# A change to a kernel

A Trainium2 kernel in raw Bass. Each change is traced through the code before it is run; then its result is given, and at the end why.

## The inputs

From the reference program:

~~~python
kernel_name = 'mk_adaln_d1_jaxref_r4_e501ff'
_drawn_inputs = setup_inputs
def setup_inputs(seed: int=0):
    np.random.seed(seed)
    _w = jnp.asarray
    def _L0_attn_setup():
        import jax, jax.numpy as jnp
        import numpy as np
        N_HEAD = 16
        key = jax.random.key(seed)
        k1, k2, k3 = jax.random.split(key, 3)
        B, T, C = (4, 512, 512)
        x = jax.random.normal(k1, (B, T, C), dtype=jnp.float32)
        W_attn = jax.random.normal(k2, (3 * C, C), dtype=jnp.float32) * 0.02
        W_proj = jax.random.normal(k3, (C, C), dtype=jnp.float32) * 0.02
        return {'x': x, 'W_attn': W_attn, 'W_proj': W_proj}
    _L0_attn_in = _L0_attn_setup()
    def _L0_ffn_setup():
        import jax, jax.numpy as jnp
        import numpy as np
        B, P = (32, 64)
        DIMS = [512, 1024, 1024, 512]
        key = jax.random.key(seed)
        ks = jax.random.split(key, 7)
        def lin(k, fan_out, fan_in):
            s = 1.0 / np.sqrt(fan_in)
            return jax.random.uniform(k, (fan_out, fan_in), jnp.float32, -s, s)
        return {'classifier_input': jax.random.normal(ks[0], (B, P, DIMS[0]), jnp.float32), 'W1': lin(ks[1], DIMS[1], DIMS[0]), 'b1': jax.random.uniform(ks[2], (DIMS[1],), jnp.float32, -0.02, 0.02), 'W2': lin(ks[3], DIMS[2], DIMS[1]), 'b2': jax.random.uniform(ks[4], (DIMS[2],), jnp.float32, -0.02, 0.02), 'W3': lin(ks[5], DIMS[3], DIMS[2]), 'b3': jax.random.uniform(ks[6], (DIMS[3],), jnp.float32, -0.02, 0.02)}
    _L0_ffn_in = _L0_ffn_setup()
    _L0_c = _w((lambda *s: np.random.randn(*s).astype(np.float32) * 0.05)(8, 512))
    _L0_wmod = _w((lambda *s: np.random.randn(*s).astype(np.float32) * 0.05)(512, 6 * 512) * 512 ** (-0.5))
    _d = {'L0_attn_x': _L0_attn_in['x'], 'L0_attn_W_attn': _L0_attn_in['W_attn'], 'L0_attn_W_proj': _L0_attn_in['W_proj'], 'L0_ffn_W1': _L0_ffn_in['W1'], 'L0_ffn_b1': _L0_ffn_in['b1'], 'L0_ffn_W2': _L0_ffn_in['W2'], 'L0_ffn_b2': _L0_ffn_in['b2'], 'L0_ffn_W3': _L0_ffn_in['W3'], 'L0_ffn_b3': _L0_ffn_in['b3'], 'L0_c': _L0_c, 'L0_wmod': _L0_wmod}
    _x0 = _d['L0_attn_x']
    _d['L0_attn_x'] = jax.random.normal(jax.random.fold_in(jax.random.key(seed), 1), (8, 512, 512), dtype=_x0.dtype)
    del _x0
    return _d
def setup_inputs(seed=0):
    import zlib
    import numpy as np
    out = dict(_drawn_inputs(seed))
    spreads = {}
    factors = {'L0_attn_W_attn': 8.0,
     'L0_attn_W_proj': 8.0,
     'L0_ffn_W1': 10.56,
     'L0_ffn_b1': 64.0,
     'L0_ffn_b2': 64.0,
     'L0_ffn_b3': 63.723,
     'L0_ffn_W2': 2.973}
    for name, (base, spread) in spreads.items():
        noise = np.random.default_rng([zlib.crc32(name.encode()), seed]).standard_normal(out[name].shape)
        drawn = base * np.exp(spread * noise) if base else spread * noise
        out[name] = jnp.asarray(drawn.astype(out[name].dtype))
    for name, factor in factors.items():
        out[name] = (out[name] * factor).astype(out[name].dtype)
    return out
~~~

## The kernel

This version passes the check below. Parts that the changes do not touch are left out, as marked.

~~~python
from contextlib import ExitStack
import concourse.bass as bass
from concourse import mybir
F32 = mybir.dt.float32
F32R = mybir.dt.float32r
F16 = mybir.dt.float16
BF16 = mybir.dt.bfloat16
ALU = mybir.AluOpType
ACT = mybir.ActivationFunctionType
AX = mybir.AxisListType
P = 128
B, T, C = 8, 512, 512
H, D = 16, 32
F = 1024
NC_ = C // P
# ... lines 16 to 18 left out
GROUPS = H // 4
UNITS = 5
SOFTMAX_SCALE = float(D) ** -0.5
P_SHIFT = 12 * 0.6931471805599453
MASKED = -1e30
EPS = 1e-5
GATE_FLOOR = 0.25
VW = 3 * D + 1
TERMS = ((0, 0), (0, 1), (1, 0))
def f32(ap):
    return ap.bitcast(F32)
# ... lines 30 to 32 left out
class Memory:
    def __init__(self, nc, ctx):
        self.nc, self.ctx = nc, ctx
    def sb(self, name, shape, dt=F32):
        return self.ctx.enter_context(self.nc.sbuf_tensor(name, shape, dt))
    def banks(self, name, n):
        return [self.ctx.enter_context(self.nc.psum_tensor(f"{name}{i}", [P, 512], F32)) for i in range(n)]
    def sem(self, name):
        return self.ctx.enter_context(self.nc.semaphore(name))
def build(nc, x, wqkv_t, wproj_t, w1_t, b1_c, w2_t, b2_c, w3_t, b3, c_t, wmod, attn_dram, gate_dram, out):
    with ExitStack() as ctx:
        mem = Memory(nc, ctx)
        ident = mem.sb("ident", [P, P])
# ... lines 46 to 57 stand in the diff
            w1 = mmem.sb("w1", [P, 2, NC_, F], F32R)
            w2 = mmem.sb("w2", [P, 2, NF, F], F32R)
# ... lines 60 to 168 stand in the diff
          (4, 0, 2, 0), (4, 1, 2, 256))
LO_ON_POOL = (0, 1, 3, 4)
LO_ON_DVE = (2,)
def diagonals(bank, u, by_key):
    first = {t: col if by_key else col + P * t for u2, _, t, col in (BY_KEY if by_key else BY_QUERY) if u2 == u}
    if u in (0, 2):
        at = list(first.values())[0]
        return bank[:, at:at + P]
    if u == 4:
        at = 0 if by_key else P
        return bank[:].rearrange("p (h n) -> p h n", h=2)[:, :, at:at + P]
    at = min(first.values())
# ... lines 181 to 183 left out
TURN, QK, V = "turn", "qk", "v"
# ... lines 185 to 202 left out
CARRIED = [[item for item, at in zip(SEQUENCE[sum(PER_SLOT):], CARRIED_AT) if at == u] for u in range(UNITS)]
assert sum(PER_SLOT) + len(CARRIED_AT) == len(SEQUENCE)
def last_item(item):
    return item[0] == TURN or item[-1] == (NC_ - 1 if item[0] == QK else 1)
def unit_of(item):
    return item if item[0] == TURN else item[:-1]
# ... lines 209 to 215 stand in the diff
    var_eps = mem.sb("var_eps", [P, NT])
    rstd = mem.sb("rstd", [P, NT])
    minus_half = mem.sb("minus_half", [P, NT])
    mod_now = mem.sb("mod_now", [P, 2 * NC_])
# ... lines 220 to 230 stand in the diff
    o_rcp = mem.sb("o_rcp", [P, 2, NT, 2, 1])
# ... lines 232 to 237 stand in the diff
    lin_done, lin_act, lin_taken, h_low = (mem.sem(n) for n in ("lin_done", "lin_act", "lin_taken", "h_low"))
    v_mid_ready, v_split = (mem.sem(n) for n in ("v_mid_ready", "v_split"))
    stack_in = [mem.sem(f"stack_in{g}") for g in range(GROUPS)]
    score_done, score_taken, max_hi, turn_done, turn_taken = (
        mem.sem(n) for n in ("score_done", "score_taken", "max_hi", "turn_done", "turn_taken"))
    max_in = [mem.sem(f"max_in{p}") for p in range(PAIRS)]
    key_done, prob_ready, lo_dve, lo_pool, pv_done, o_taken, o_scaled, consts, ones_ready = (
        mem.sem(n) for n in ("key_done", "prob_ready", "lo_dve", "lo_pool", "pv_done", "o_taken", "o_scaled",
                             "consts", "ones_ready"))
    o_out = [mem.sem(f"o_out{g}") for g in range(2)]
# ... lines 248 to 256 stand in the diff
        return V_UNITS * n + NT * g + t
    def v_before(g, t):
        place = ORDER.index((V, g, t))
        return max([NT * o[1] + o[2] + 1 for i, o in enumerate(ORDER[:place]) if o[0] == V and (place - i) % 2 == 0],
# ... lines 261 to 274 left out
    def before_first():
        return [item for p in range(NEXT_FROM, PAIRS) for step in WORK[p] for item in step]
# ... lines 277 to 285 left out
    with nc.Block() as block:
        @block.sync
        def _(sp):
            def load_x(n):
                for t in range(NT):
                    sp.dma_start(xt[:, t, :], x[n, t * P:(t + 1) * P, :]).then_inc(x_in[t], 16)
            def load_stack(n, g):
                sp.wait_ge(lin_taken, LIN_CREDITS + lin_no(n, (QK, 2 * g + 1)) + 1)
                for block_row, (q_part, k_part) in enumerate(((0, 0), (1, 0), (0, 1))):
# ... lines 295 to 301 stand in the diff
                    load_stack(n, item[1] // 2)
# ... lines 303 to 311 stand in the diff
                for u in range(UNITS):
                    for n, item in work(b, p, u, more):
                        after_item(n, item)
                    done = behind(b, p, 4, first)
                    if u == 1 and done and done[1] % 2:
                        g = done[1] // 2
                        wait_apart(sp, o_scaled, SCALED_CREDITS + PAIRS * done[0] + done[1] + 1, (o_out[0], 16))
                        cols = slice(g * P, (g + 1) * P)
                        sp.dma_start(attn_dram[done[0], :, cols].rearrange("(t p) n -> p t n", p=P),
                                     o[:, g % 2]).then_inc(o_out[g % 2], 16)
# ... lines 322 to 342 stand in the diff
                    pool.wait_ge(lin_taken, LIN_CREDITS + lin_no(n, item) + 1)
                    nc.gpsimd.tensor_tensor(h[:, 1, c, :], full[:, c % 2, :], f32(h[:, 0, c, :]), ALU.subtract)\
                        .then_inc(h_low, 1)
                if item[0] != V or not last_item(item):
                    return
                g, t = item[1:3]
                hs = slice(g * H // 2, (g + 1) * H // 2)
                rest = full[:, ORDER.index((V, g, t)) % 2, 0:C // 2].rearrange("p (h d) -> p h d", d=D)
                pool.wait_ge(v_mid_ready, v_no(n, g, t) + 1)
                nc.gpsimd.tensor_tensor(v[:, t, hs, 0:D], rest, v[:, t, hs, 2 * D:3 * D], ALU.subtract)\
# ... lines 353 to 358 stand in the diff
                    if key and u in LO_ON_POOL:
                        pool.wait_ge(prob_ready, KEY_CREDITS + unit_no(*key, u) + 1)
                        nc.gpsimd.tensor_tensor(prob_lo[:, key[1] % 2, u, :], prob[:, u, :],
                                                prob_hi[:, key[1] % 2, u, :], ALU.subtract).then_inc(lo_pool, 1)
                    done = behind(b, p, 4, first)
                    if u == 0 and done:
                        n, q = done
                        pool.wait_ge(o_taken, O_CREDITS + H * n + 2 * q + 2)
                        g = q // 2
                        if q % 2 == 0:
                            pool.wait_ge(o_out[g % 2], 16 + 16 * (GROUPS // 2 * n + g // 2))
# ... lines 370 to 376 left out
                        inverse_deviation(b + 1)
# ... lines 378 to 383 stand in the diff
            def modulate(n, c):
                if c == 0:
                    act.wait_ge(mod_ready, n + 1)
                if c < 2:
                    act.wait_ge(v_split, V_CREDITS - 1 + c + V_UNITS * n)
                if c >= 2:
                    act.wait_ge(h_low, NC_ * n + c - 1)
                nc.scalar.activation(full[:, c % 2, :], lin_bank_of((TURN, c))[:], ACT.Identity,
                                     scale=mod_now[:, NC_ + c:NC_ + c + 1], bias=mod_now[:, c:c + 1])\
# ... lines 393 to 403 left out
            def after_item(n, item, very_first=False):
                if not last_item(item):
                    return
                unit = unit_of(item)
                if item[0] == QK and item[1] % 2 == 0 and not (very_first and item[1] < 4):
                    g = item[1] // 2
                    act.wait_ge(stack_in[(g - 2) % GROUPS], 16 * STACK_DMAS * (n + 1 if g >= 2 else n))
                act.wait_ge(lin_done, lin_no(n, unit) + 1)
                if item[0] == TURN:
                    modulate(n, item[1])
                elif item[0] == QK:
# ... lines 415 to 422 stand in the diff
                    if key:
                        n, q = key
                        bank = key_bank[(UNITS * q + u) % 2]
                        act.wait_ge(key_done, unit_no(n, q, u) + 1)
                        if u == 0:
                            act.wait_ge(pv_done, PV_CREDITS + H * n + 2 * (q - 2) + 2)
                        nc.scalar.activation(prob_hi[:, q % 2, u, :], bank[:], ACT.Exp, scale=SOFTMAX_SCALE,
                                             bias=P_SHIFT)
                        if u in LO_ON_DVE:
                            act.wait_ge(lo_dve, len(LO_ON_DVE) * (PAIRS * n + q) + LO_ON_DVE.index(u) + 1)
                        else:
                            act.wait_ge(lo_pool, len(LO_ON_POOL) * (PAIRS * n + q) + LO_ON_POOL.index(u) + 1)
                        nc.scalar.activation(prob[:, u, :], bank[:], ACT.Exp, scale=SOFTMAX_SCALE, bias=P_SHIFT)\
                            .then_inc(prob_ready, 1)
                    turned = behind(b, p, 1, first)
                    if u == 2 and turned:
# ... lines 439 to 445 stand in the diff
            over_batches(act, slot)
        @block.vector
        def _(dve):
            dve.sem_inc(lin_taken, LIN_CREDITS)
            dve.sem_inc(v_split, V_CREDITS)
# ... lines 451 to 459 left out
                    nc.vector.bn_aggr(mean_var[:, t, :], stats[:, t, :]).then_inc(aggr_done, 1)
# ... lines 461 to 466 stand in the diff
                for t in tiles:
                    nc.vector.tensor_scalar(xt[:, t, :], xt[:, t, :], mean_var[:, t, 0:1], rstd[:, t:t + 1],
                                            ALU.subtract, ALU.mult).then_inc(x_norm, 1)
            def h_high(n, c):
                nc.vector.tensor_scalar(h[:, 0, c, :], lin_bank_of((TURN, c))[:], mod_now[:, NC_ + c:NC_ + c + 1],
                                        mod_now[:, c:c + 1], ALU.mult, ALU.add).then_inc(lin_taken, 1)
            def qk_lo(f):
                nc.vector.tensor_tensor(qk_parts[:, f // 2 % 2, f % 2, 1, :], lin_bank_of((QK, f))[:],
                                        f32(qk_parts[:, f // 2 % 2, f % 2, 0, :]), ALU.subtract).then_inc(lin_taken, 1)
            def heads(ap):
                return ap.rearrange("p (h d) -> p h d", d=D)
            def v_rest(n, g, t):
# ... lines 479 to 483 left out
                nc.vector.tensor_tensor(rest, heads(lin_bank_of((V, g, t))[:, 0:C // 2]), v[:, t, hs, D:2 * D],
                                        ALU.subtract).then_inc(lin_taken, 1)
            def after_item(n, item):
                if not last_item(item):
                    return
                if item[0] == TURN:
                    dve.wait_ge(lin_act, lin_no(n, item) + 1)
                    h_high(n, item[1])
                    return
                dve.wait_ge(lin_act, lin_no(n, unit_of(item)) + 1)
                if item[0] == QK:
# ... lines 495 to 505 stand in the diff
                    dve.wait_ge(o_scaled, PAIRS * n + q + 1)
                parts = o_bank[:, 0:NT * VW].rearrange("p (t w) -> p t w", t=NT)
                nc.vector.tensor_reduce(o_sum[:, q % 2, :, hh, :],
                                        parts[:, :, 0:3 * D].rearrange("p t (k d) -> p t d k", k=3),
                                        axis=AX.X, op=ALU.add)
# ... lines 511 to 516 stand in the diff
                        dve.wait_ge(turn_done, PAIRS * n + q + 1)
# ... lines 518 to 521 left out
                        nc.vector.scalar_tensor_tensor(
                            out=max_rows[:, 1, :], in0=turn_bank[0:2 * NT, 0:P], scalar=-1.0,
                            in1=f32(max_rows[:, 0, :]), op0=ALU.mult, op1=ALU.subtract).then_inc(turn_taken, 1)
# ... lines 525 to 527 left out
                    if p < PAIRS:
                        bank = score_bank[(UNITS * p + u) % 2]
# ... lines 530 to 539 left out
                    if key and u in LO_ON_DVE:
                        dve.wait_ge(prob_ready, KEY_CREDITS + unit_no(*key, u) + 1)
                        nc.vector.tensor_tensor(prob_lo[:, key[1] % 2, u, :], prob[:, u, :],
                                                prob_hi[:, key[1] % 2, u, :], ALU.subtract).then_inc(lo_dve, 1)
                    for n, item in work(b, p, u, more):
                        after_item(n, item)
                    if more and (p, u) in STATS_AT:
# ... lines 547 to 552 stand in the diff
        @block.tensor
        def _(pe):
            def turn(n, c):
                if c == 0:
                    pe.wait_ge(x_norm, NT * (n + 1))
                bank = lin_bank_of((TURN, c))
                for t in range(NT):
                    mm = nc.tensor.transpose(bank[:, t * P:(t + 1) * P], xt[:, t, c * P:(c + 1) * P], ident[:])
                return mm
# ... lines 562 to 574 stand in the diff
                                              wqkv[:, wl, c, at:at + C // 2],
                                              start=(c == 0 and k == 0), stop=(c == NC_ - 1 and k == 2))
                return mm
            def do_item(n, item):
                if item[0] == TURN or item[-1] == 0:
                    place = ORDER.index(unit_of(item))
                    pe.wait_ge(lin_taken, lin_no(n, unit_of(item)) + 1)
                if item[0] == TURN:
                    mm = turn(n, item[1])
# ... lines 584 to 596 stand in the diff
                    pe.wait_ge(score_taken, unit_no(b, p, u) + 1)
                    nc.tensor.matmul(diagonals(bank, u, False), ident_bf[:], mask_for(mask_qk, u),
                                     start=True, stop=False, skip_group_check=True)
                if key:
                    bank = key_bank[(UNITS * key[1] + u) % 2]
                    pe.wait_ge(prob_ready, unit_no(*key, u) + 1)
                    nc.tensor.matmul(diagonals(bank, u, True), ident_bf[:], mask_for(mask_kq, u),
                                     start=True, stop=False, skip_group_check=True)
            def scores_by_query(b, p, u):
                bank = score_bank[(UNITS * p + u) % 2]
                if u == 0:
# ... lines 608 to 615 stand in the diff
                bank = key_bank[(UNITS * p + u) % 2]
                if u == 0:
# ... lines 618 to 625 stand in the diff
                head = 2 * p + hh
                if hh == 0:
                    pe.wait_ge(lo_dve, len(LO_ON_DVE) * (PAIRS * b + p + 2))
                    pe.wait_ge(lo_pool, len(LO_ON_POOL) * (PAIRS * b + p + 2))
                    if p % (PAIRS // 2) == 0:
                        pe.wait_ge(v_split, V_CREDITS + V_UNITS * b + NT * (p // (PAIRS // 2) + 1))
                pe.wait_ge(o_taken, O_CREDITS + H * b + head)
                place = {t: (u, col) for u, h2, t, col in BY_KEY if h2 == hh}
                for i in range(NT):
                    for j in range(i + 1):
                        u, col = place[j]
                        at = col + P * (i - j)
                        for part, low in ((prob_hi, 0), (prob_lo, D)):
                            mm = nc.tensor.matmul(o_bank[:, i * VW + low:(i + 1) * VW], part[:, p % 2, u, at:at + P],
                                                  v[:, j, head, low:VW], start=(j == 0 and part is prob_hi),
# ... lines 641 to 647 stand in the diff
                        scores_by_query(b, p, u)
                    if key:
                        scores_by_key(*key, u)
                    turned = behind(b, p, 1, first)
# ... lines 652 to 664 left out
CH = 256
CT = CH // P
# ... lines 667 to 671 left out
def mlp(nc, mem, x, attn_dram, gate_dram, weights, b1_c, b2_c, b3, ident, mod_cols, out):
    (_, wproj), (_, w1), (_, w2), (_, w3) = weights
# ... lines 674 to 679 left out
    at = mem.sb("attn_tiles", [P, CT, C])
# ... lines 681 to 700 left out
    w_hi, w_split = mem.sem("mlp_w_hi"), mem.sem("mlp_w_split")
# ... lines 702 to 709 left out
     rstd_ready, x_norm, mod_ready, out_step, out_ready, consts) = (mem.sem(n) for n in (
         "f_done", "f_act", "f_hi", "f_split", "t_done", "t_act", "t_taken", "gate_step", "x2_ready",
         "mlp_stats_done", "mlp_aggr_done", "mlp_var_ready", "mlp_rstd_ready", "mlp_x_norm", "mlp_mod_ready",
         "out_step", "out_ready", "mlp_consts"))
# ... lines 714 to 727 left out
        for half in range(HALVES):
# ... lines 729 to 732 left out
        for half in range(HALVES):
# ... lines 734 to 740 left out
    with nc.Block() as block:
        @block.sync
        def _(sp):
            def load_gate(tile, b, which, sem):
                sp.dma_start(tile[:], gate_dram[b:b + 1, which * C:(which + 1) * C].to_broadcast([P, C])
                             if isinstance(b, int) else
                             gate_dram[bass.ds(b, 1), which * C:(which + 1) * C].to_broadcast([P, C])).then_inc(sem, 16)
            def load_attn(b, half):
                sp.dma_start(at[:], tiles(attn_dram, b, half)).then_inc(at_in, 16)
            def load_x(b, half):
                sp.dma_start(xt[:, half], tiles(x, b, half)).then_inc(res_in[half], 16)
            held = (out_done[0], 16)
            load_attn(0, 0)
            for i, (src, _, c) in enumerate(strips):
                over = strip_at[i] + src.shape[1] - RING_WORDS
                if over > 0:
                    sp.wait_ge(w_split, sum(a < over for a in strip_at))
                sp.dma_start(strip(i), src[c * P:(c + 1) * P, :]).then_inc(strip_in[i % 8], 16)
                if i == PROJ_READY - 1:
                    load_x(0, 0)
                    load_gate(ga, 0, 0, ga_in)
                    sp.dma_start(b1_cols[:], b1_c).then_inc(const_in, 16)
                if i == W1_READY + 3:
                    sp.wait_ge(f_done, rows_no(0, NC_))
                    load_attn(0, 1)
                if i == W1_READY + 1:
                    load_gate(gb, 0, 1, gb_in)
                    sp.dma_start(b2_cols[:], b2_c).then_inc(const_in, 16)
                    sp.dma_start(b3_rows[:], b3.to_broadcast([P, C])).then_inc(const_in, 16)
            def chunk(k, b, half, more):
                nb, nh = following(b, half)
                if more:
                    if not (k_is_first(k)):
                        wait_apart(sp, f_done, rows_no(k, NC_), held)
                        load_attn(nb, nh)
                    wait_apart(sp, out_done[nh], 16 * (b + half + 1), held)
                    load_x(nb, nh)
                    if nh == 0:
                        wait_apart(sp, t_taken, T_CREDITS + proj_no(k, CT), held)
                        load_gate(ga, nb, 0, ga_in)
                if more and nh == 0:
                    sp.wait_ge(out_ready, CT * (k + 1))
                    load_gate(gb, nb, 1, gb_in)
            over_chunks(sp, chunk)
        @block.gpsimd
        def _(pool):
            nc.gpsimd.memset(minus_half[:], -0.5).then_inc(consts, 1)
            pool.wait_ge(consts, 1)
            def inverse_deviation(k):
                pool.wait_ge(var_ready, k + 1)
                nc.gpsimd.tensor_tensor(rstd[:], var_eps[:], minus_half[:], ALU.pow).then_inc(rstd_ready, 1)
            inverse_deviation(0)
            def chunk(k, b, half, more):
                if more:
                    inverse_deviation(k + 1)
            over_chunks(pool, chunk)
        @block.scalar
        def _(act):
# ... lines 799 to 804 left out
            def modulate(k, b, c):
# ... lines 806 to 809 left out
                nc.scalar.activation(full[:, c % 2, :], fbank[c % 4][:, 0:CH], ACT.Identity,
                                     scale=mod_now[:, NC_ + c:NC_ + c + 1], bias=mod_now[:, c:c + 1])\
                    .then_inc(f_act, 1)
            def hidden(k, layer, f):
                act.wait_ge(f_done, layer_no(k, layer, f) + 1)
                act.wait_ge(f_split, layer_no(k, layer, f) + 1)
                bias = (b1_cols, b2_cols)[layer - 1]
# ... lines 817 to 851 left out
        def _(dve):
# ... lines 853 to 1028 left out
    attn_dram = nc.dram_tensor("attn_dram", (B, T, C), F32, kind="Internal").ap()
    gate_dram = nc.dram_tensor("gate_dram", (B, 2 * C), F32, kind="Internal").ap()
    out = nc.dram_tensor("out", (B, T, C), F32, kind="ExternalOutput").ap()
    build(nc, attn_dram=attn_dram, gate_dram=gate_dram, out=out, **ins)
    result = run_bass_kernel_spmd(nc, [arrays], core_ids=[0])
    return result.results[0]["out"]
~~~

## The check

Each version is built for the chip and then run in the instruction-level simulator with its race detector on. The run must end, and the outputs must be finite and agree with the reference within bounds. A version can fail by a data race, a semaphore race, a deadlock, NaN or inf, wrong values, a read of memory that it has not written, or a refusal by the build. The simulator fills memory that was never written with NaN and refuses most reads of bytes that still belong to an earlier tile.

## Change 1, to the kernel above

~~~diff
--- before.py
+++ after.py
@@ -46,12 +46,7 @@
         mod_cols = mem.sb("mod_cols", [P, 2, 2 * NC_, B])
         with ExitStack() as attention_ctx:
             amem = Memory(nc, attention_ctx)
-            wqkv = amem.sb("wqkv", [P, 2, NC_, 3 * C], F32R)
-            mask_qk = amem.sb("mask_qk", [P, P], BF16)
-            mask_kq = amem.sb("mask_kq", [P, P], BF16)
-            ident_bf = amem.sb("ident_bf", [P, P], BF16)
-            setup(nc, ident, mod_cols, wqkv, mask_qk, mask_kq, ident_bf, wqkv_t, c_t, wmod, gate_dram)
-            attention(nc, amem, x, wqkv, ident, mask_qk, mask_kq, ident_bf, mod_cols, attn_dram)
+            attention(nc, amem, x, wqkv_t, c_t, wmod, ident, mod_cols, attn_dram, gate_dram)
         with ExitStack() as mlp_ctx:
             mmem = Memory(nc, mlp_ctx)
             wproj = mmem.sb("wproj", [P, 2, NC_, C], F32R)
@@ -60,109 +55,10 @@
             w3 = mmem.sb("w3", [P, 2, NF, C], F32R)
             weights = ((wproj_t, wproj), (w1_t, w1), (w2_t, w2), (w3_t, w3))
             mlp(nc, mmem, x, attn_dram, gate_dram, weights, b1_c, b2_c, b3, ident, mod_cols, out)
-def setup(nc, ident, mod_cols, wqkv, mask_qk, mask_kq, ident_bf, wqkv_t, c_t, wmod, gate_dram):
-    SIX = 6 * C
-    GATES = (2, 5)
-    with ExitStack() as ctx:
-        mem = Memory(nc, ctx)
-        raw = mem.sb("wqkv_raw", [P, NC_, 3 * C])
-        wm = mem.sb("wmod_sb", [P, NC_, SIX])
-        cc = mem.sb("c_sb", [P, NC_, B])
-        silu = mem.sb("silu", [P, NC_, B])
-        rows = mem.sb("mod_rows", [B, SIX])
-        flip = mem.sb("gate_abs", [B, 2, C])
-        sign = mem.sb("gate_sign", [B, 2, C])
-        gates = mem.sb("gates", [B, 2, C])
-        psum = mem.banks("mod_psum", 7)
-        c_in, gates_out = mem.sem("c_in"), mem.sem("gates_out")
-        raw_in = [mem.sem(f"raw_in{c}") for c in range(NC_)]
-        wm_in = [mem.sem(f"wm_in{c}") for c in range(NC_)]
-        pool_step, exp_done, silu_step, mod_mm, rows_done = (
-            mem.sem(n) for n in ("pool_step", "exp_done", "silu_step", "mod_mm", "rows_done"))
-        gate_in, gate_step, col_mm, w_hi, w_lo = (
-            mem.sem(n) for n in ("gate_in", "gate_step", "col_mm", "w_hi", "w_lo"))
-        with nc.Block() as block:
-            @block.sync
-            def _(sp):
-                sp.dma_start(cc[:], c_t.rearrange("(c p) b -> p c b", p=P)).then_inc(c_in, 16)
-                for c in range(NC_):
-                    sp.dma_start(raw[:, c, :], wqkv_t[c * P:(c + 1) * P, :]).then_inc(raw_in[c], 16)
-                for c in range(NC_):
-                    sp.dma_start(wm[:, c, :], wmod[c * P:(c + 1) * P, :]).then_inc(wm_in[c], 16)
-                sp.wait_ge(gate_step, 5)
-                sp.dma_start(gate_dram.rearrange("b (g n) -> b g n", g=2), gates[:]).then_inc(gates_out, 16)
-                sp.wait_ge(gates_out, 16)
-            @block.gpsimd
-            def _(pool):
-                nc.gpsimd.memset(ident[:], 0.0).then_inc(pool_step, 1)
-                nc.gpsimd.memset(ident_bf[:], 0.0).then_inc(pool_step, 1)
-                nc.gpsimd.memset(mask_qk[:], 0.0).then_inc(pool_step, 1)
-                nc.gpsimd.memset(mask_kq[:], 0.0).then_inc(pool_step, 1)
-                pool.wait_ge(pool_step, 4)
-                for m in (ident, ident_bf):
-                    nc.gpsimd.affine_select(out=m[:], in_=m[:], compare_op=ALU.not_equal, fill=1.0, base=0,
-                                            pattern=[[-1, P]], channel_multiplier=1).then_inc(pool_step, 1)
-                nc.gpsimd.affine_select(out=mask_qk[:], in_=mask_qk[:], compare_op=ALU.is_ge, fill=MASKED, base=0,
-                                        pattern=[[-1, P]], channel_multiplier=1).then_inc(pool_step, 1)
-                nc.gpsimd.affine_select(out=mask_kq[:], in_=mask_kq[:], compare_op=ALU.is_ge, fill=MASKED, base=0,
-                                        pattern=[[1, P]], channel_multiplier=-1).then_inc(pool_step, 1)
-            @block.scalar
-            def _(act):
-                act.wait_ge(c_in, 16)
-                nc.scalar.activation(silu[:], cc[:], ACT.Exp, scale=-1.0).then_inc(exp_done, 1)
-                for c in range(NC_):
-                    act.wait_ge(raw_in[c], 16)
-                    nc.scalar.copy(wqkv[:, 0, c, :], raw[:, c, :]).then_inc(w_hi, 1)
-                for j, plus in ((0, 0.0), (1, 1.0), (3, 0.0), (4, 1.0)):
-                    act.wait_ge(mod_mm, j + 1)
-                    nc.scalar.activation(rows[:, j * C:(j + 1) * C], psum[j][0:B, :], ACT.Identity, bias=plus)\
-                        .then_inc(rows_done, 1)
-            @block.vector
-            def _(dve):
-                dve.wait_ge(exp_done, 1)
-                nc.vector.tensor_scalar_add(silu[:], silu[:], 1.0).then_inc(silu_step, 1)
-                dve.wait_ge(silu_step, 1)
-                nc.vector.reciprocal(silu[:], silu[:]).then_inc(silu_step, 1)
-                dve.wait_ge(silu_step, 2)
-                nc.vector.tensor_tensor(silu[:], silu[:], cc[:], ALU.mult).then_inc(silu_step, 1)
-                for c in range(NC_):
-                    dve.wait_ge(w_hi, c + 1)
-                    nc.vector.tensor_tensor(wqkv[:, 1, c, :], raw[:, c, :], f32(wqkv[:, 0, c, :]), ALU.subtract)\
-                        .then_inc(w_lo, 1)
-                for j in GATES:
-                    dve.wait_ge(mod_mm, j + 1)
-                    nc.vector.tensor_copy(rows[:, j * C:(j + 1) * C], psum[j][0:B, :]).then_inc(gate_in, 1)
-                dve.wait_ge(gate_in, 2)
-                g = rows[:].rearrange("b (s j n) -> b s j n", s=2, j=3)[:, :, 2, :]
-                nc.vector.tensor_scalar(sign[:], g, 0.0, 2.0, ALU.is_ge, ALU.mult).then_inc(gate_step, 1)
-                nc.vector.scalar_tensor_tensor(out=flip[:], in0=g, scalar=-1.0, in1=g, op0=ALU.mult, op1=ALU.max)\
-                    .then_inc(gate_step, 1)
-                dve.wait_ge(gate_step, 2)
-                nc.vector.tensor_scalar_add(sign[:], sign[:], -1.0).then_inc(gate_step, 1)
-                nc.vector.tensor_scalar_max(flip[:], flip[:], GATE_FLOOR).then_inc(gate_step, 1)
-                dve.wait_ge(gate_step, 4)
-                nc.vector.tensor_tensor(gates[:], sign[:], flip[:], ALU.mult).then_inc(gate_step, 1)
-                dve.wait_ge(col_mm, 1)
-                nc.vector.tensor_copy(mod_cols[:].rearrange("p s j b -> p (s j b)"), psum[6][:, 0:4 * NC_ * B])
-            @block.tensor
-            def _(pe):
-                pe.wait_ge(silu_step, 3)
-                for c in range(NC_):
-                    pe.wait_ge(wm_in[c], 16)
-                    for j in range(6):
-                        mm = nc.tensor.matmul(psum[j][0:B, :], silu[:, c, :], wm[:, c, j * C:(j + 1) * C],
-                                              start=(c == 0), stop=(c == NC_ - 1))
-                        if c == NC_ - 1:
-                            mm.then_inc(mod_mm, 1)
-                pe.wait_ge(pool_step, 8)
-                pe.wait_ge(rows_done, 4)
-                for s in range(2):
-                    for j in range(2):
-                        for c in range(NC_):
-                            at = ((s * 2 + j) * NC_ + c) * B
-                            src = (3 * s + j) * C + c * P
-                            mm = nc.tensor.transpose(psum[6][:, at:at + B], rows[:, src:src + P], ident[0:B, 0:B])
-                mm.then_inc(col_mm, 1)
+SHIFT, SCALE, GATE = range(3)
+MOD_LOADS = [(3 * s + j, j) for s in range(2) for j in (SHIFT, SCALE)] + [(3 * s + GATE, s) for s in range(2)]
+W_BLOCK = 2 * P
+W_ORDER = [0, C, 2 * C, W_BLOCK, C + W_BLOCK, 2 * C + W_BLOCK]
 BY_QUERY = ((0, 0, 3, 0), (1, 0, 2, 0), (1, 0, 0, 384), (2, 1, 3, 0), (3, 1, 2, 0), (3, 1, 0, 384),
             (4, 0, 1, 0), (4, 1, 1, 256))
 BY_KEY = ((0, 0, 0, 0), (1, 0, 3, 0), (1, 0, 1, 128), (2, 1, 0, 0), (3, 1, 3, 0), (3, 1, 1, 128),
@@ -209,7 +105,13 @@
 ORDER = [unit_of(i) for i in SEQUENCE if last_item(i)]
 LIN = len(ORDER)
 assert LIN % 2 == 0
-def attention(nc, mem, x, wqkv, ident, mask_qk, mask_kq, ident_bf, mod_cols, attn_dram):
+def attention(nc, mem, x, wqkv_t, c_t, wmod, ident, mod_cols, attn_dram, gate_dram):
+    wqkv = mem.sb("wqkv", [P, 2, NC_, 3 * C], F32R)
+    mask_qk = mem.sb("mask_qk", [P, P], BF16)
+    mask_kq = mem.sb("mask_kq", [P, P], BF16)
+    ident_bf = mem.sb("ident_bf", [P, P], BF16)
+    cc = mem.sb("c_sb", [P, NC_, B])
+    silu = mem.sb("silu", [P, NC_, B])
     xt = mem.sb("x_tiles", [P, NT, C])
     stats = mem.sb("bn_stats", [P, NT, 6])
     mean_var = mem.sb("mean_var", [P, NT, 2])
@@ -220,11 +122,20 @@
     full = mem.sb("full", [P, 2, T])
     h = mem.sb("h_parts", [P, 2, NC_, T], F32R)
     qk_parts = mem.sb("qk_parts", [P, 2, 2, 2, T], F32R)
-    stack = mem.sb("stack", [P, 2, H, T], F32R)
+    stack = [mem.sb(f"stack{g}", [P, 2, 4, T], F32R) for g in range(GROUPS // 2)]
+    with ExitStack() as raw_ctx:
+        raw = Memory(nc, raw_ctx).sb("wqkv_raw", [P, NC_, 3 * C])
+    stack += [mem.sb(f"stack{g}", [P, 2, 4, T], F32R) for g in range(GROUPS // 2, GROUPS)]
     v = mem.sb("v_parts", [P, NT, H, VW], BF16)
     row_max = mem.sb("row_max", [P, 2, 2, NT])
     max_rows = mem.sb("max_rows", [2 * NT, 2, P], F32R)
+    with ExitStack() as gate_ctx:
+        gmem = Memory(nc, gate_ctx)
+        sign = gmem.sb("gate_sign", [B, 2, C])
+        gates = gmem.sb("gates", [B, 2, C])
     prob = mem.sb("prob", [P, UNITS, 512])
+    with ExitStack() as wm_ctx:
+        wm = Memory(nc, wm_ctx).sb("wmod_sb", [P, 2, NC_, C])
     prob_hi = mem.sb("prob_hi", [P, 2, UNITS, 512], F16)
     prob_lo = mem.sb("prob_lo", [P, 2, UNITS, 512], F16)
     o_sum = mem.sb("o_sum", [P, 2, NT, 2, D])
@@ -232,6 +143,11 @@
     o = mem.sb("o_rows", [P, 2, NT, P])
     score_bank, key_bank, lin_bank = mem.banks("score", 2), mem.banks("key_score", 2), mem.banks("lin", 2)
     o_bank, turn_bank = mem.banks("o_bank", 1)[0], mem.banks("turn", 1)[0]
+    c_in, gates_out = mem.sem("c_in"), mem.sem("gates_out")
+    raw_in = [mem.sem(f"raw_in{k}") for k in range(len(W_ORDER))]
+    wm_in = [mem.sem(f"wm_in{j}") for j in range(2)]
+    pool_step, exp_done, silu_step, mod_mm, mod_taken, gate_step, w_hi, w_lo = (
+        mem.sem(n) for n in ("pool_step", "exp_done", "silu_step", "mod_mm", "mod_taken", "gate_step", "w_hi", "w_lo"))
     x_in = [mem.sem(f"x_in{t}") for t in range(NT)]
     aggr_done, var_ready, rstd_ready, x_norm, mod_ready = (
         mem.sem(n) for n in ("aggr_done", "var_ready", "rstd_ready", "x_norm", "mod_ready"))
@@ -248,9 +164,19 @@
     LIN_CREDITS, SCORE_CREDITS, KEY_CREDITS, PV_CREDITS, SCALED_CREDITS, V_CREDITS = 2, 2, 2, 4, 2, 2
     O_CREDITS = 1
     STACK_DMAS = 3 * 4
+    MOD_STEPS, GATE_STEPS = 2, 10
     V_UNITS = 2 * NT
     def lin_no(n, unit):
         return LIN * n + ORDER.index(unit)
+    def w_block(tile, k):
+        return tile[:, :, W_ORDER[k]:W_ORDER[k] + W_BLOCK]
+    def w_ready(f):
+        at = (f % 2) * C + f // 2 * P
+        return 1 + max(k for k, first in enumerate(W_ORDER) if first <= at < first + W_BLOCK)
+    def load_mod(engine, i):
+        column, half = MOD_LOADS[i]
+        engine.dma_start(wm[:, half], wmod.rearrange("(c p) n -> p c n", p=P)[:, :, column * C:(column + 1) * C])\
+            .then_inc(wm_in[half], 16)
     def lin_bank_of(unit):
         return lin_bank[ORDER.index(unit) % 2]
     def v_no(n, g, t):
@@ -295,7 +221,7 @@
                     for j in range(4):
                         src = f32(qk_parts[32 * j:32 * j + 32, g % 2, :, :, :]).rearrange("p s l n -> p (s l) n")
                         step = 2 + k_part - q_part
-                        sp.dma_start(f32(stack[32 * block_row:32 * block_row + 32, :, 4 * g + j, :]),
+                        sp.dma_start(f32(stack[g][32 * block_row:32 * block_row + 32, :, j, :]),
                                      src[:, q_part:q_part + step + 1:step, :]).then_inc(stack_in[g], 16)
             def after_item(n, item):
                 if item[0] == QK and item[1] % 2 and last_item(item):
@@ -303,9 +229,20 @@
             for g in range(2):
                 sp.sem_inc(o_out[g], 16)
             load_x(0)
-            for item in before_first():
-                after_item(0, item)
+            for k, first in enumerate(W_ORDER):
+                sp.dma_start(w_block(raw, k), wqkv_t.rearrange("(c p) n -> p c n", p=P)[:, :, first:first + W_BLOCK])\
+                    .then_inc(raw_in[k], 16)
+            for step in (1, 2):
+                sp.wait_ge(mod_mm, step)
+                for half in range(2):
+                    load_mod(sp, 2 * step + half)
+                for item in before_first():
+                    if item[0] == QK and item[1] // 2 == step - 1:
+                        after_item(0, item)
             def slot(b, p, first, more):
+                if first and p == 2:
+                    sp.wait_ge(gate_step, GATE_STEPS)
+                    sp.dma_start(gate_dram.rearrange("b (g n) -> b g n", g=2), gates[:]).then_inc(gates_out, 16)
                 if p == 0 and more:
                     wait_apart(sp, lin_done, lin_no(b, (TURN, NC_ - 1)) + 1, (o_out[0], 16))
                     load_x(b + 1)
@@ -322,21 +259,35 @@
             over_batches(sp, slot)
             for g in range(2):
                 sp.wait_ge(o_out[g], 16 + 16 * B * GROUPS // 2)
+            sp.wait_ge(gates_out, 16)
         @block.gpsimd
         def _(pool):
             nc.gpsimd.memset(minus_half[:], -0.5).then_inc(consts, 1)
+            nc.gpsimd.memset(ident[:], 0.0).then_inc(pool_step, 1)
+            nc.gpsimd.memset(ident_bf[:], 0.0).then_inc(pool_step, 1)
+            nc.gpsimd.memset(mask_qk[:], 0.0).then_inc(pool_step, 1)
+            nc.gpsimd.memset(mask_kq[:], 0.0).then_inc(pool_step, 1)
             pool.wait_ge(consts, 1)
+            pool.wait_ge(pool_step, 4)
+            for m in (ident, ident_bf):
+                nc.gpsimd.affine_select(out=m[:], in_=m[:], compare_op=ALU.not_equal, fill=1.0, base=0,
+                                        pattern=[[-1, P]], channel_multiplier=1).then_inc(pool_step, 1)
+            nc.gpsimd.affine_select(out=mask_qk[:], in_=mask_qk[:], compare_op=ALU.is_ge, fill=MASKED, base=0,
+                                    pattern=[[-1, P]], channel_multiplier=1).then_inc(pool_step, 1)
+            nc.gpsimd.affine_select(out=mask_kq[:], in_=mask_kq[:], compare_op=ALU.is_ge, fill=MASKED, base=0,
+                                    pattern=[[1, P]], channel_multiplier=-1).then_inc(pool_step, 1)
             pool.sem_inc(lo_pool, len(LO_ON_POOL))
             pool.sem_inc(o_scaled, SCALED_CREDITS)
+            def ones(g):
+                pool.wait_ge(ones_ready, g + 1)
+                nc.gpsimd.memset(f32(stack[g][3 * D:3 * D + 2, 1, :, :]), 1.0).then_inc(ones_ready, 1)
             def inverse_deviation(n):
                 pool.wait_ge(var_ready, n + 1)
                 nc.gpsimd.tensor_tensor(rstd[:], var_eps[:], minus_half[:], ALU.pow).then_inc(rstd_ready, 1)
+            nc.gpsimd.memset(v[:, :, :, 3 * D:VW], 1.0).then_inc(ones_ready, 1)
+            ones(0)
+            pool.wait_ge(ones_ready, 2)
             inverse_deviation(0)
-            pool.wait_ge(rstd_ready, 1)
-            nc.gpsimd.memset(f32(stack[3 * D:3 * D + 2, 1, :, :]), 1.0).then_inc(ones_ready, 1)
-            pool.wait_ge(ones_ready, 1)
-            nc.gpsimd.memset(v[:, :, :, 3 * D:VW], 1.0).then_inc(ones_ready, 1)
-            pool.wait_ge(ones_ready, 2)
             def low_part(n, item):
                 if item[0] == TURN:
                     c = item[1]
@@ -353,6 +304,13 @@
                     .then_inc(v_split, 1)
             for item in before_first():
                 low_part(0, item)
+            pool.wait_ge(h_low, NC_)
+            pool.wait_ge(v_split, V_CREDITS + sum(item[0] == V and last_item(item) for item in before_first()))
+            ones(1)
+            pool.wait_ge(w_lo, len(W_ORDER))
+            for g in range(GROUPS // 2, GROUPS):
+                ones(g)
+            pool.wait_ge(ones_ready, 1 + GROUPS)
             def slot(b, p, first, more):
                 for u in range(UNITS):
                     key = behind(b, p, 2, first)
@@ -378,6 +336,9 @@
             over_batches(pool, slot)
         @block.scalar
         def _(act):
+            act.dma_start(cc[:], c_t.rearrange("(c p) b -> p c b", p=P)).then_inc(c_in, 16)
+            for i in range(2):
+                load_mod(act, i)
             act.sem_inc(prob_ready, KEY_CREDITS)
             act.sem_inc(turn_taken, 1)
             act.sem_inc(max_in[PAIRS - 1], 32)
@@ -415,8 +376,18 @@
                     qk_hi(item[1])
                 else:
                     v_high_parts(n, item[1], item[2])
+            def weights_high(k):
+                act.wait_ge(raw_in[k], 16)
+                nc.scalar.copy(w_block(wqkv[:, 0], k), w_block(raw, k)).then_inc(w_hi, 1)
+            act.wait_ge(c_in, 16)
+            nc.scalar.activation(silu[:], cc[:], ACT.Exp, scale=-1.0).then_inc(exp_done, 1)
+            for k in range(3):
+                weights_high(k)
             for item in before_first():
                 after_item(0, item, very_first=True)
+                if item == (TURN, NC_ - 1):
+                    for k in range(3, len(W_ORDER)):
+                        weights_high(k)
             def slot(b, p, first, more):
                 for u in range(UNITS):
                     key = behind(b, p, 2, first)
@@ -439,7 +410,7 @@
                         n, q = turned
                         act.wait_ge(turn_taken, 1 + PAIRS * n + q + 1)
                         for part in range(2):
-                            act.dma_start(f32(stack[3 * D + part:3 * D + part + 1, 0, 2 * q:2 * q + 2, :]),
+                            act.dma_start(f32(stack[q // 2][3 * D + part:3 * D + part + 1, 0, 2 * (q % 2):2 * (q % 2) + 2, :]),
                                           f32(max_rows[:, part, :])).then_inc(max_in[q], 16)
                     for n, item in work(b, p, u, more):
                         after_item(n, item)
@@ -461,6 +432,7 @@
             def variance(n):
                 dve.wait_ge(aggr_done, NT * (n + 1))
                 nc.vector.tensor_scalar_add(var_eps[:], mean_var[:, :, 1], EPS).then_inc(var_ready, 1)
+            def take_mod(n):
                 nc.vector.tensor_copy(mod_now[:], mod_cols[:, 0, :, n]).then_inc(mod_ready, 1)
             def normalise(n, tiles):
                 dve.wait_ge(rstd_ready, n + 1)
@@ -495,11 +467,49 @@
                     qk_lo(item[1])
                 else:
                     v_rest(n, item[1], item[2])
+            def weights_low(k):
+                dve.wait_ge(w_hi, k + 1)
+                nc.vector.tensor_tensor(w_block(wqkv[:, 1], k), w_block(raw, k), f32(w_block(wqkv[:, 0], k)),
+                                        ALU.subtract).then_inc(w_lo, 1)
+            def take_columns(s):
+                dve.wait_ge(mod_mm, s + 1)
+                made = o_bank[:, s * 2 * NC_ * B:(s + 1) * 2 * NC_ * B].rearrange("p (j b) -> p j b", b=B)
+                nc.vector.tensor_copy(mod_cols[:, s, 0:NC_, :], made[:, 0:NC_]).then_inc(mod_taken, 1)
+                nc.vector.tensor_scalar_add(mod_cols[:, s, NC_:2 * NC_, :], made[:, NC_:2 * NC_], 1.0)\
+                    .then_inc(mod_taken, 1)
+            def take_gate(g):
+                rows = key_bank[g][0:B, :]
+                dve.wait_ge(mod_mm, 3 + g)
+                nc.vector.tensor_scalar(sign[:, g], rows, 0.0, 0.5, ALU.is_ge, ALU.subtract).then_inc(gate_step, 1)
+                nc.vector.tensor_copy(gates[:, g], rows).then_inc(gate_step, 1)
+                dve.wait_ge(gate_step, 5 * g + 2)
+                nc.vector.scalar_tensor_tensor(out=gates[:, g], in0=gates[:, g], scalar=-1.0, in1=gates[:, g],
+                                               op0=ALU.mult, op1=ALU.max).then_inc(gate_step, 1)
+                dve.wait_ge(gate_step, 5 * g + 3)
+                nc.vector.tensor_scalar(gates[:, g], gates[:, g], GATE_FLOOR, 2.0, ALU.max, ALU.mult)\
+                    .then_inc(gate_step, 1)
+                dve.wait_ge(gate_step, 5 * g + 4)
+                nc.vector.tensor_tensor(gates[:, g], gates[:, g], sign[:, g], ALU.mult).then_inc(gate_step, 1)
+            dve.wait_ge(exp_done, 1)
+            nc.vector.tensor_scalar_add(silu[:], silu[:], 1.0).then_inc(silu_step, 1)
+            dve.wait_ge(silu_step, 1)
+            nc.vector.reciprocal(silu[:], silu[:]).then_inc(silu_step, 1)
+            dve.wait_ge(silu_step, 2)
+            nc.vector.tensor_tensor(silu[:], silu[:], cc[:], ALU.mult).then_inc(silu_step, 1)
             row_stats(0, range(NT))
             variance(0)
             normalise(0, range(NT))
+            for k in range(3):
+                weights_low(k)
+            take_columns(0)
+            dve.wait_ge(mod_taken, 2)
+            take_mod(0)
             for item in before_first():
                 after_item(0, item)
+                if item == (TURN, NC_ - 1):
+                    for k in range(3, len(W_ORDER)):
+                        weights_low(k)
+            take_columns(1)
             def gather_output(n, q, hh):
                 dve.wait_ge(pv_done, PV_CREDITS + H * n + 2 * q + hh + 1)
                 if hh == 0:
@@ -511,6 +521,8 @@
                 nc.vector.reciprocal(o_rcp[:, q % 2, :, hh, :], parts[:, :, 3 * D:VW]).then_inc(o_taken, 1)
             def slot(b, p, first, more):
                 for u in range(UNITS):
+                    if first and p == 1 and u in (0, 2):
+                        take_gate(u // 2)
                     turned = behind(b, p, 1, first)
                     if u == 2 and turned:
                         n, q = turned
@@ -547,6 +559,7 @@
                         row_stats(b + 1, (STATS_AT.index((p, u)),))
                     if more and (p, u) == STATS_AT[-1]:
                         variance(b + 1)
+                        take_mod(b + 1)
                     if more and (p, u) in NORM_AT:
                         normalise(b + 1, (NORM_AT.index((p, u)),))
             over_batches(dve, slot)
@@ -562,13 +575,17 @@
             def qk_terms(n, f, c):
                 if f == 0:
                     pe.wait_ge(h_low, NC_ * n + c + 1)
+                if isinstance(n, int) and n == 0 and c == 0:
+                    pe.wait_ge(w_lo, w_ready(f))
                 at = (f % 2) * C + (f // 2) * P
                 for k, (wl, hl) in enumerate(TERMS):
                     mm = nc.tensor.matmul(lin_bank_of((QK, f))[:], wqkv[:, wl, c, at:at + P], h[:, hl, c, :],
                                           start=(c == 0 and k == 0), stop=(c == NC_ - 1 and k == 2))
                 return mm
-            def v_terms(g, t, i):
+            def v_terms(n, g, t, i):
                 at = 2 * C + g * C // 2
+                if isinstance(n, int) and n == 0 and i == 0:
+                    pe.wait_ge(w_lo, 1 + W_ORDER.index(at))
                 for c in (2 * i, 2 * i + 1):
                     for k, (wl, hl) in enumerate(TERMS):
                         mm = nc.tensor.matmul(lin_bank_of((V, g, t))[:, 0:C // 2], h[:, hl, c, t * P:(t + 1) * P],
@@ -584,13 +601,33 @@
                 elif item[0] == QK:
                     mm = qk_terms(n, item[1], item[2])
                 else:
-                    mm = v_terms(*item[1:])
+                    mm = v_terms(n, *item[1:])
                 if last_item(item):
                     mm.then_inc(lin_done, 1)
+            def mod_columns(s):
+                for j in (SHIFT, SCALE):
+                    pe.wait_ge(wm_in[j], 16 * (s + 1))
+                    for block in range(NC_):
+                        at = ((s * 2 + j) * NC_ + block) * B
+                        for c in range(NC_):
+                            mm = nc.tensor.matmul(o_bank[:, at:at + B], wm[:, j, c, block * P:(block + 1) * P],
+                                                  silu[:, c, :], start=(c == 0), stop=(c == NC_ - 1))
+                mm.then_inc(mod_mm, 1)
+            def gate_rows(g):
+                pe.wait_ge(wm_in[g], 16 * 3)
+                for c in range(NC_):
+                    mm = nc.tensor.matmul(key_bank[g][0:B, :], silu[:, c, :], wm[:, g, c, :],
+                                          start=(c == 0), stop=(c == NC_ - 1))
+                mm.then_inc(mod_mm, 1)
             pe.sem_inc(pv_done, PV_CREDITS)
+            pe.wait_ge(silu_step, 3)
+            mod_columns(0)
+            pe.wait_ge(pool_step, 8)
             for item in before_first():
                 do_item(0, item)
-            pe.wait_ge(ones_ready, 2)
+                if item == (QK, 1, NC_ - 1):
+                    pe.wait_ge(mod_taken, MOD_STEPS)
+                    mod_columns(1)
             def masks(b, p, u, key):
                 if p < PAIRS:
                     bank = score_bank[(UNITS * p + u) % 2]
@@ -608,8 +645,9 @@
                     pe.wait_ge(stack_in[p // 2], 16 * STACK_DMAS * (b + 1))
                 for _, hh, t, col in (r for r in BY_QUERY if r[0] == u):
                     head, n = 2 * p + hh, P * (t + 1)
-                    mm = nc.tensor.matmul(bank[:, col:col + n], stack[0:3 * D, 0, head, t * P:(t + 1) * P],
-                                          stack[0:3 * D, 1, head, 0:n], start=False, stop=True,
+                    rows = stack[head // 4][0:3 * D, :, head % 4, :]
+                    mm = nc.tensor.matmul(bank[:, col:col + n], rows[:, 0, t * P:(t + 1) * P], rows[:, 1, 0:n],
+                                          start=False, stop=True,
                                           skip_group_check=True)
                 mm.then_inc(score_done, 1)
             def scores_by_key(b, p, u):
@@ -618,8 +656,9 @@
                     pe.wait_ge(max_in[p], (64 if p == PAIRS - 1 else 32) + 32 * b)
                 for _, hh, t, col in (r for r in BY_KEY if r[0] == u):
                     head, n = 2 * p + hh, T - P * t
-                    mm = nc.tensor.matmul(bank[:, col:col + n], stack[0:3 * D + 2, 1, head, t * P:(t + 1) * P],
-                                          stack[0:3 * D + 2, 0, head, t * P:T], start=False, stop=True,
+                    rows = stack[head // 4][0:3 * D + 2, :, head % 4, :]
+                    mm = nc.tensor.matmul(bank[:, col:col + n], rows[:, 1, t * P:(t + 1) * P], rows[:, 0, t * P:T],
+                                          start=False, stop=True,
                                           skip_group_check=True)
                 mm.then_inc(key_done, 1)
             def weighted_values(b, p, hh):
@@ -641,7 +680,14 @@
                                                   stop=(j == i and part is prob_lo))
                 mm.then_inc(pv_done, 1)
             def slot(b, p, first, more):
+                if first and p == 2:
+                    pe.wait_ge(gate_step, GATE_STEPS)
+                    pe.wait_ge(ones_ready, 1 + GROUPS)
+                if first and p == 3:
+                    pe.wait_ge(mod_taken, 2 * MOD_STEPS)
                 for u in range(UNITS):
+                    if first and p == 0 and u in (2, 4):
+                        gate_rows(u // 2 - 1)
                     key = behind(b, p, 2, first)
                     masks(b, p, u, key)
                     if p < PAIRS:
~~~

### Trace

1. Hunks in order.
- `build`: the separate `setup` block goes; `attention` gets `wqkv_t, c_t, wmod, gate_dram`.
- Constants: `MOD_LOADS`, `W_ORDER` (six 256-column blocks).
- Tiles: `stack` becomes four tiles; `raw`, `sign`/`gates` and `wm` sit in scopes closed before the next tile is made.
- Semaphores: `raw_in`, `wm_in`, `mod_mm`, `mod_taken`, `gate_step`, `gates_out` and others join the one block.
- SP: weight loads, modulation loads, the gate store at first `p == 2`, a final `gates_out` wait.
- Pool: masks, identities, `ones(g)`.
- ACT: early DMAs, Exp, `weights_high`.
- DVE: silu, `weights_low`, `take_columns`, `take_gate`, `take_mod`.
- PE: `w_lo` waits, `mod_columns` in `o_bank`, `gate_rows` in `key_bank`, split `stack` operands.

2. Overlays, bytes per partition. `raw` is 4·1536·4 = 24576; `stack2` + `stack3` are 2·16384 = 32768, so `raw` lies inside them. `sign` and `gates` are 4096 each, at 0..4095 and 4096..8191 of the space that `prob` (5·512·4 = 10240) then takes. `wm` is 2·4·512·4 = 16384, beneath `prob_hi` + `prob_lo` = 20480. Each closed `ExitStack` frees its bytes before the next `mem.sb`; that reuse is the evident purpose of the scopes.

3. Is `raw` free before `stack2`/`stack3` are written? Pool's `ones(2)` and `ones(3)` follow `pool.wait_ge(w_lo, len(W_ORDER))`, and each `w_lo` follows its `w_hi`, so both readers are through. SP's group-2 stack load waits for `lin_taken` of `(QK, 5)`, which the DVE increments after all six `weights_low`, and the VectorE queue is FIFO. Closed by the `lin_taken` wait.

4. Modulation loads. Each half of `wm` is loaded three times, giving `wm_in` 16, 32, 48. ACT issues loads 0 and 1; SP issues 2 and 3 after `mod_mm` 1, and 4 and 5 after `mod_mm` 2. PE increments on the last matmul of each pass, and the Trainium skill's TensorE page says matmuls complete in program order, so a reload meets no remaining reader. Loads 4 and 5 are columns 2 and 5, matching `gate_rows(0)` and `gate_rows(1)` at 48.

5. Does the prologue stall? PE needs `silu_step` 3: ACT's Exp waits only on `c_in`, and DVE's three ops follow. `mod_columns(0)` gives `mod_mm` 1. DVE normalises, needs `w_hi` 1..3, which ACT gives before any item, then takes columns and sets `mod_ready`. PE goes through turns and QK, and after `(QK, 1, 3)` waits `mod_taken` 2, already given. SP's step 1 needs QK 1 taken, which lies before `mod_columns(1)`; step 2 follows `mod_mm` 2. No cycle in the printed lines.

6. PSUM. `mod_columns` uses columns 0..127 of `o_bank`; pass 1 waits `mod_taken` 2, so DVE's reads of pass 0 are done. The first weighted values come at `p == 3` behind `pe.wait_ge(mod_taken, 2 * MOD_STEPS)`. `gate_rows` uses `key_bank[0]` and `key_bank[1]` at slot 0; DVE reads them in slot 1; the first key masks come at `p == 2` after `gate_step` 10. These bank handovers are guarded. Each `mod_columns` group finishes its four matmuls before the next opens, so `start` clears no open sum.

7. Weights: `w_ready(0)` is 1, `w_ready(1)` (column 512) is 2, `w_ready(5)` (column 768) is 5. V at 1024 waits 3 and V at 1280 waits 6. Each names the last block it needs. These agree with `W_ORDER`.

8. Gate arithmetic: `sign` is (g ≥ 0) − 0.5, ±0.5; the magnitude is max(|g|, 0.25)·2; the product is the old value. `gate_step` is 5 per gate, 10 in all.

9. `prob_hi` over `wm`: ACT's first write, slot 2 `u == 0`, waits `key_done` 1. PE issued that key score after both `gate_rows`, so `wm` is read out. `prob_lo` is later still. This overlay is ordered.

10. `prob` over `sign`/`gates`: what ends the reads of `gates`? DVE's last access is `gate_step` 10, which PE awaits at `p == 2`, so ACT's `key_done` wait covers DVE. But the store also reads it: `sp.dma_start(gate_dram.rearrange(...), gates[:]).then_inc(gates_out, 16)`, issued only after the same `gate_step` 10. PE and SP are released by the same value, with nothing between them.

11. Run slot 2 of batch 0 on ACT. At `u == 0` it writes `prob[:, 0, :]`, bytes 0..2047, over `sign`, whose readers are finished. At `u == 2` it writes `prob[:, 2, :]`, bytes 4096..6143, and at `u == 3` bytes 6144..8191: exactly `gates` on partitions 0..7. Its waits are `key_done`, `pv_done` (covered by credits here), `lo_dve`/`lo_pool`, and work-item waits.

12. Does any of these imply `gates_out`? `key_done` comes from PE, which awaits `score_taken`, `prob_ready`, `stack_in[0]` and `max_in`, none from the store. `lo_pool` and `lo_dve` come from `prob_ready`. ACT's `stack_in` waits concern other DMAs; issue order on SP's queue is not completion order, and the DMA page says only a DMA's full semaphore count shows it done. The only wait, `sp.wait_ge(gates_out, 16)`, stands after all batches. The old `setup` waited for `gates_out` inside its own block, before attention began.

13. Remaining places. The ones rows start at partition 96 and each `ones(g)` follows the previous count; PE waits `1 + GROUPS` = 5 before key scores. The max-row DMAs index `stack[q // 2]` at `2 * (q % 2)`, the old head positions. No further fault shows. Some of ACT's helper lines are left out, but they belong to linear items and no printed line ties them to `gates_out`.

14. Weighing: the unordered pair is SP's DMA read of `gates` and ACT's write of `prob[:, 2, :]` in slot 2 of the first batch. It exists on every schedule, even where timing leaves the bytes intact, so the race detector should report it ahead of any wrong value. A data race is forecast.

Verdict before the run: it fails with a data race (chance of passing: 10 in 100).

### Result

The version failed with a data race.

~~~text
RaceCondition: Single-core race (core 0)
WRITE(prob) without proper synchronization with prior op READ(gates) that updates gates_out to 16, but this WRITE only waited on gates_out >= 0. The prior op is SDMA packets on HWDGE queue of SP (qSPDynamicHW) engines 0,1,2,3,4,5,6,7 (#42 on engine 0).
Prior Instruction I-103 :  SP DMACopy wait:S[gate_step]>=10 out=[dt.float32@gate_dram_set:[[1024, 8], [1, 1024]]] in=[dt.float32@gates_set:[[1024, 8], [1, 1024]]] queue=qSPDynamicHW mode=Copy oob_is_err=True cce_op=AluOpType.bypass single_packet=False ant_dge_precooked=True  update:S[gates_out]+=16
Current Instruction I-941 : ACT Activation wait:S[lo_dve]>=1 out=[dt.float32@prob_set+1024:[[2560, 128], [1, 512]]] in=[dt.float32@key_score0_set:[[512, 128], [1, 512]], 8.317766166719343, 0.1767766952966369, 0] func=ActivationFunctionType.Exp  update:S[prob_ready]++1
~~~

## Trying a fix

Steps 10 to 12 found this fault. I-103 is SP's store of `gates`, completing `gates_out` at 16. I-941 is ACT's `prob[:, 2, :]` write: offset 1024 floats, byte 4096, with `lo_dve` 1. ACT needs `gates_out` 16 there, before the first overlapping write; later writes inherit it.

~~~diff
--- before.py
+++ after.py
@@ -404,4 +404,6 @@
                         else:
                             act.wait_ge(lo_pool, len(LO_ON_POOL) * (PAIRS * n + q) + LO_ON_POOL.index(u) + 1)
+                        if first and p == 2 and u == 2:
+                            act.wait_ge(gates_out, 16)
                         nc.scalar.activation(prob[:, u, :], bank[:], ACT.Exp, scale=SOFTMAX_SCALE, bias=P_SHIFT)\
                             .then_inc(prob_ready, 1)
~~~

The wait orders the complete store before bytes 4096 to 8191 of `prob` are first written; units 0 and 1 touch only `sign`. SP issues the store at the start of slot 2, after `gate_step` 10 from slot 1, and its earlier stack loads need only earlier items, so no cycle appears. No count or space changes. The remaining risk is a hidden fault in another overlay, though the `wm` and `raw` handovers trace as ordered. Chance of passing: 86 in 100.

The patched version passed the check.

The run confirms that ACT's wait clears the reported race and leaves the schedule able to finish in the simulator; the patched version was not run on a chip. The patch cures the fault. It keeps the overlay and the early store, and gives up only ACT's freedom to write `prob[:, 2, :]` in slot 2 of the first batch, and to go on past it, before that store has landed. The definitions of `work` and `behind` are left out, so the try's claim that no cycle appears rests partly on lines that are not printed; the run bears it out in the simulator.

## Why change 1 failed

The deciding rule is from the Trainium skill's DMA page: a DMA's full completion count shows that it has finished with its bytes, and neither issue order nor the value that starts the DMA shows it. For a read, awaiting the full count of a later DMA on the same rings would serve too, because within one ring a later packet's write comes after an earlier packet's read. The reported race shows that no such wait stood before I-941. Before the change `setup` waited for `gates_out` inside its own block, before attention began. A chip could store overwritten gates, which `mlp` later loads, so this is no mere checker objection.

The trace in hindsight. The forecast was right, by the right cause. Steps 10 to 12 decided it: one `gate_step` value releases SP and PE, and no printed ACT wait implies `gates_out`. The message names the pair of step 14.

Step 12's list for `key_done`, "score_taken, prob_ready, stack_in[0] and max_in", is incomplete: in slot 2 PE also waits for `stack_in[p // 2]`, which is `stack_in[1]`, plus `gate_step` and `ones_ready` 5. PE's linear items also wait for counts such as `lin_taken`. None of these shows that the store has completed, so the finding stands.

Step 12 also traces `lo_pool` and `lo_dve` to `prob_ready`. In slot 2 of the first batch ACT's waits for them are met by starting credits: `pool.sem_inc(lo_pool, len(LO_ON_POOL))` gives the 4 that ACT needs at most. The credit of `lo_dve` is not printed, but VectorE's own increment for unit 2 waits for a `prob_ready` that ACT gives only after that wait. Credits show nothing of the store either.

Step 11's list of ACT's waits leaves out `turn_taken` at `u == 2`, which comes after the write of `prob[:, 2, :]` and before that of `prob[:, 3, :]`. VectorE increments it, and none of VectorE's waits ahead of that increment implies `gates_out`, so it does not show the store's completion either. Step 13 leaves ACT's omitted helper lines open; the message settles that no wait covered this pair. The patched version's simulator run supports steps 3 to 9.

To carry over. When a change reuses a tile's bytes while a DMA may still read them, check that the first write to each overlapping part of the new tile is ordered after the end of that read. A wait for the DMA's full completion count gives that order, whether the writing engine makes it or another engine's wait carries it there; a wait for the event that started the DMA does not.
